# A change to a kernel

A Trainium2 kernel in raw Bass. Each change is traced through the code before it is run; then its result is given, and at the end why.

## The inputs

The reference program's inputs, by name, type and shape:

~~~text
L0_attn_x: float32 [2, 2048, 256]
L0_attn_ln_g: float32 [256]
L0_attn_ln_b: float32 [256]
L0_attn_W_in: float32 [256, 1024]
L0_attn_conv_w: float32 [512, 1, 4]
L0_attn_conv_b: float32 [512]
L0_attn_W_b: float32 [512, 16]
L0_attn_W_c: float32 [512, 16]
L0_attn_W_delta: float32 [512, 512]
L0_attn_b_delta: float32 [512]
L0_attn_log_A: float32 [512, 16]
L0_attn_Dp: float32 [512]
L0_attn_W_out: float32 [512, 256]
L0_ffn_rW1: float32 [256, 512]
L0_ffn_rb1: float32 [512]
L0_ffn_rW2: float32 [512, 4]
L0_ffn_rb2: float32 [4]
L0_ffn_We1: float32 [4, 256, 1024]
L0_ffn_be1: float32 [4, 1024]
L0_ffn_We2: float32 [4, 1024, 256]
L0_ffn_be2: float32 [4, 256]
L1_attn_Wq: float32 [256, 256]
L1_attn_bq: float32 [256]
L1_attn_Wk: float32 [256, 256]
L1_attn_bk: float32 [256]
L1_attn_Wv: float32 [256, 256]
L1_attn_bv: float32 [256]
L1_attn_Wo: float32 [256, 256]
L1_attn_bo: float32 [256]
L1_attn_Wqs: float32 [3, 16]
L1_attn_bqs: float32 [3]
L1_attn_Wks: float32 [3, 16]
L1_attn_bks: float32 [3]
L1_attn_Wvs: float32 [3, 16]
L1_attn_bvs: float32 [3]
L1_attn_temp: float32 []
L1_ffn_W1: float32 [256, 1024]
L1_ffn_b1: float32 [1024]
L1_ffn_W2: float32 [1024, 256]
L1_ffn_b2: float32 [256]
~~~

## The kernel

This version passes the check below. Parts that the changes do not touch are left out, as marked.

~~~python
from contextlib import ExitStack
import numpy as np
import concourse.bass as bass
from concourse import mybir
F32 = mybir.dt.float32
BF16 = mybir.dt.bfloat16
I32 = mybir.dt.int32
ALU = mybir.AluOpType
ACT = mybir.ActivationFunctionType
AX = mybir.AxisListType
P = 128
B, L, D = 2, 2048, 256
TOK = B * L
CH = 512
NCH = TOK // CH
CB = L // CH
TT = CH // P
# ... lines 18 to 21 left out
TAPS = 4
NE = 4
RB = 2 * D // P
HB = 4 * D // P
NH = 16
HD = D // NH
C3 = 3
# ... lines 29 to 34 stand in the diff
        engine.wait_ge(semaphore, value)
def wait_alone(engine, passed, semaphore, value):
    at_least(engine, semaphore, value)
    engine.sem_inc(passed, 1)
def layer_norm(nc, dve, steps, c, src, dst, tmp, passed):
    done = [0]
    def step(last, alone=False):
        last.then_inc(steps, 1)
        done[0] += 1
        if alone:
            wait_alone(dve, passed, steps, c * LN_STEPS + done[0])
        else:
            dve.wait_ge(steps, c * LN_STEPS + done[0])
    stats, mv, ve, half, seed, r, t = tmp
    n = src.shape[1]
    for i in range(n):
        last = nc.vector.bn_stats(stats[:, i, :], src[:, i, :])
    step(last, alone=True)
    for i in range(n):
        last = nc.vector.bn_aggr(mv[:, i, :], stats[:, i, :])
    step(last)
    step(nc.vector.tensor_scalar(ve, mv[:, :, 1], EPS, None, ALU.add))
    step(nc.vector.tensor_scalar(half, ve, -0.5, None, ALU.mult))
    step(nc.vector.tensor_scalar(seed, ve.bitcast(I32), 1, None, ALU.logical_shift_right))
    step(nc.vector.tensor_scalar(r.bitcast(I32), seed, -1.0, float(RSQRT_SEED), ALU.mult, ALU.add))
    for _ in range(3):
        step(nc.vector.tensor_tensor(t, r, r, ALU.mult))
        step(nc.vector.tensor_tensor(t, t, half, ALU.mult))
        step(nc.vector.scalar_tensor_tensor(r, t, 1.5, r, ALU.add, ALU.mult))
    for i in range(n):
        last = nc.vector.tensor_scalar(dst[:, i, :], src[:, i, :], mv[:, i, 0:1], r[:, i:i + 1],
# ... lines 66 to 71 stand in the diff
            sb(name + "_seed", [P, TT], I32)[:], sb(name + "_r", [P, TT])[:],
            sb(name + "_t", [P, TT])[:])
SLOT_OF_DOWN = [7, 8, 9, 10, 11, 12, 15, 16]
DOWN_BANK = [4, 5, 4, 5, 4, 4, 5, 4]
DOWN_AFTER = [None, None, 0, 1, 2, 4, 3, 5]
SLOT_OF_UP = [6, 7, 8, 9, 10, 11, 13, 14]
C_RING = 2
def mamba_moe_qkv(nc, a, scr, chunks=NCH):
    with ExitStack() as ctx:
        def sb(name, shape, dt=F32):
            return ctx.enter_context(nc.sbuf_tensor(name, shape, dt))
# ... lines 83 to 90 left out
        cols = sb("cols", [P, a["cols"].shape[1]])
        neg_a = sb("neg_a", [P, NS * DB])
        r_w1 = sb("r_w1", [P, KD, RB * P])
        r_w2 = sb("r_w2", [P, RB, NE])
        r_b2 = sb("r_b2", [P, NE])
        e_w1 = sb("e_w1", [P, 2, KD, HB * P])
        e_w2 = sb("e_w2", [P, 2, HB, D])
        e_b2 = sb("e_b2", [NE, D])
# ... lines 99 to 107 left out
        xn_tok = sb("xn_tok", [P, TT, D])
# ... lines 109 to 125 left out
        x1_tok = sb("x1_tok", [P, TT, D])
        x2_tok = sb("x2_tok", [P, TT, D])
        x1T = sb("x1T", [P, KD, CH])
        lg = sb("lg", [P, TT, NE])
        lmax = sb("lmax", [P, TT])
        lexp = sb("lexp", [P, TT, NE])
        prob = sb("prob", [P, TT, NE])
        beats = sb("beats", [P, NE, TT, NE])
        rank = sb("rank", [P, TT, NE])
        cw = sb("cw", [P, TT, NE])
        cwT = sb("cwT", [NE, TT, P])
        hid = sb("hid", [P, HB, CH])
        rh = hid[:, 0:RB, :]
        x2T = x1T
        vT = hid[:, 0:2, :]
        v_tok = hid[:, 6:8, :].rearrange("p a (s n) -> p (a s) n", n=D)
        q_f = sb("q_f", [P, KD, CH])
        k_f = sb("k_f", [P, KD, CH])
        bc_rest = q_f[0:6 * NS, 0, :]
        bc_mid = q_f[0:6 * NS, 1, :].bitcast(BF16)[:, 0:CH]
        cr = soft[0:CX, 0:2, :]
        kb_f = cr[0:NH, 1, :]
        xc = hid[0:CX, 4:6, :]
# ... lines 149 to 154 stand in the diff
            soft_ready delta_ready du_ready bc_steps b_mm c_stored decay_ready bx_ready h_ready state_kept
# ... lines 156 to 162 stand in the diff
        c_loaded = [sem(f"c_loaded{i}") for i in range(C_RING)]
        w1_loaded = [sem("w1_loaded0"), sem("w1_loaded1")]
        w2_loaded = [sem("w2_loaded0"), sem("w2_loaded1")]
        order = [("router", i) for i in range(RB)] + [("logits", 0)]
        order += [("up", 0, i) for i in range(HB)] + [("cwT", i) for i in range(2)]
        order += [("up", 1, i) for i in range(HB)] + [("base", i) for i in range(2)]
        order += [("up", e, i) for e in (2, 3) for i in range(HB)]
# ... lines 170 to 195 left out
        def inside(c):
            return not isinstance(c, int) or 0 <= c < chunks
# ... lines 198 to 204 left out
                    (temp[:], a["temp"])]
        W_MAMBA = 16 * len(mamba_loads)
        W_MOE = 16 * (len(moe_loads) + len(moe_rows))
        @block.sync
        def _(sp):
            def load_x(c):
                at_least(sp, s["xn_turned"], c)
# ... lines 212 to 218 stand in the diff
                at_least(sp, s["hc_ready"], c * NS + n - C_RING + 1)
                sp.dma_start(c_sb[:, n % C_RING, :], scr["c"][bass.ds(c * NS + n, 1), :].partition_broadcast(P))\
                    .then_inc(c_loaded[n % C_RING], 16)
            def store_c(c):
                sp.wait_ge(s["bc_copied"], c + 1)
                sp.dma_start(scr["c"][bass.ds(c * NS, NS), :], bc_f[NS:2 * NS, :]).then_inc(s["c_stored"], 16)
            def load_w1(c, e):
                if e >= 2:
                    wait_full(sp, c, ("up", e - 2, HB - 1))
                elif not isinstance(c, int) or c > 0:
                    wait_full(sp, c - 1, ("up", e + 2, HB - 1))
                sp.dma_start(e_w1[:, e % 2], a["e_w1"][:, e]).then_inc(w1_loaded[e % 2], 16)
            def load_w2(c, e):
                at_least(sp, s["down_mm"], c * 2 * NE + 2 * (e - 2) + 2)
# ... lines 233 to 239 stand in the diff
                tok = bass.ds(c * CH, CH)
                for pair in range(2):
                    wait_read(sp, c, ("v_tok", pair))
                    sp.sem_inc(s["passed_sp"], 1)
                sp.dma_start(scr["v"][tok, :].rearrange("(s p) n -> p s n", p=P), v_tok)\
                    .then_inc(s["v_stored"], 16)
            def store_parts(c, i, name):
                wait_alone(sp, s["passed_sp"], s["parts_steps"], c * 8 + 4 * i + 4)
                for m in range(KD):
                    rows = bass.ds((c // CB) * D + m * P, P)
                    sp.dma_start(scr[name][rows, bass.ds(c % CB, 1), :, :].rearrange("p o i t -> p (o i) t"),
                                 parts[:, :, m, :]).then_inc(s[name + "_stored"], 16)
            def store_kb(c):
                wait_alone(sp, s["passed_sp"], s["kb_steps"], c * 5 + 5)
                sp.dma_start(scr["kb"][bass.ds((c // CB) * NH, NH), bass.ds(c % CB, 1), :, :]
                             .rearrange("p o i t -> p (o i) t"), kb_parts[:]).then_inc(s["kb_stored"], 16)
            def iteration(i):
                f, m, q = i + 1, i - 1, i - 2
                for n in range(NS):
                    if inside(i) and n + 2 < NS:
                        load_c(i, n + 2)
                    if n == 1 and inside(m):
                        load_w2(m, 1)
                    if n == 2 and inside(m):
                        load_residual(m)
                    if n == 2 and inside(q):
                        store_x2(q)
                    if n == 4 and inside(q):
                        store_v(q)
                    if n == 7 and inside(i + 2):
                        load_x(i + 2)
                    if n == 8 and inside(q):
                        store_parts(q, 0, "q")
                    if n in (8, 10) and inside(m):
                        load_w1(m, 2 + (n - 8) // 2)
# ... lines 275 to 286 left out
                    if n == 15 and inside(f):
                        wait_alone(sp, s["passed_sp"], s["c_stored"], 16 * (f + 1))
# ... lines 289 to 299 left out
            for t, src in moe_rows:
                sp.dma_start(t, src.partition_broadcast(P)).then_inc(s["w_moe"], 16)
# ... lines 302 to 307 left out
        @block.tensor
        def _(pe):
            mm = nc.tensor.matmul
            def broadcast(c, n):
                if n == 0:
                    pe.wait_ge(s["bc_steps"], c * 5 + 5)
                at_least(pe, s["bx_ready"], 2 * (c * NS + n - 1))
# ... lines 315 to 321 stand in the diff
                        last = nc.tensor.transpose(ps[:, 4 + k, i * P:(i + 1) * P],
                                                   xn_tok[:, i, k * P:(k + 1) * P], ident[:])
                last.then_inc(s["xn_turned"], 1)
            def project_x(c, blocks):
                for e in blocks:
                    if e < 2:
                        pe.wait_ge(s["xnT_ready"], c * KD + KD)
# ... lines 329 to 361 left out
            def project_out(c):
                pe.wait_ge(s["g_ready"], c + 1)
                at_least(pe, s["abs_ready"], (c + 2) * DB if not isinstance(c, int) or c + 2 <= chunks
                         else chunks * DB)
                at_least(pe, s["down_read"], c * 2 * NE)
                for i in (2, 3, 0, 1):
                    o = ps[:, 4 + i // 2, (i % 2) * D:(i % 2 + 1) * D]
                    for m in range(DB):
                        last = mm(o, g[:, m, i * P:(i + 1) * P], w_out[:, m, :],
# ... lines 371 to 377 stand in the diff
                                                   x1_tok[:, i, k * P:(k + 1) * P], ident[:])
                last.then_inc(s["x1_turned"], 1)
            def router(c):
                pe.wait_ge(s["x1T_ready"], c + 1)
                for i in range(RB):
                    wait_free(pe, c, ("router", i))
                    for k in range(KD):
# ... lines 385 to 389 left out
                for i in range(TT):
                    for k in range(RB):
                        last = mm(bank(("logits", 0))[:, i * NE:(i + 1) * NE],
# ... lines 393 to 395 left out
            def turn_weights(c):
                pe.wait_ge(s["router_steps"], c * 8 + 8)
                for j in range(2):
                    wait_free(pe, c, ("cwT", j))
                    for i in range(2):
                        last = nc.tensor.transpose(bank(("cwT", j))[0:NE, i * P:(i + 1) * P],
# ... lines 402 to 420 left out
            def down(c, e, pair):
# ... lines 422 to 429 left out
                if DOWN_AFTER[at] is not None:
                    pe.wait_ge(s["down_read"], c * 2 * NE + DOWN_AFTER[at] + 1)
# ... lines 432 to 434 left out
                for i in range(2):
                    for k in range(HB):
                        last = mm(ps[:, DOWN_BANK[at], i * D:(i + 1) * D],
                                  hid[:, k, (2 * pair + i) * P:(2 * pair + i + 1) * P],
                                  e_w2[:, e % 2, k, :], start=k == 0, stop=k == HB - 1)
                last.then_inc(s["down_mm"], 1)
            def project(c, key, w, rhs, rows=P):
                wait_free(pe, c, key)
                for k in range(KD):
                    last = mm(bank(key)[0:rows], w[:, k, :], rhs[:, k, :],
# ... lines 445 to 451 stand in the diff
                        last = nc.tensor.transpose(bank(("x2T", k))[:, i * P:(i + 1) * P],
                                                   x2_tok[:, i, k * P:(k + 1) * P], ident[:])
                    full(last, ("x2T", k))
            def project_v(c):
                wait_read(pe, c, ("x2T", 0))
                wait_read(pe, c, ("x2T", 1))
# ... lines 458 to 481 left out
            def add_keys(c, i):
# ... lines 483 to 489 left out
                at_least(pe, s["down_read"], (c + 1) * 2 * NE)
# ... lines 491 to 493 left out
            def key_bias(c, i):
                pe.wait_ge(s["kadd_read"], (c + 1) * KD)
                if inside(i - 1):
                    pe.wait_ge(s["down_read"], (i - 1) * 2 * NE + 1)
                pe.sem_inc(s["passed_pe"], 1)
                mm(ps[0:NH, 4, :], bqs[:], cr[:, 0, :], start=True, stop=True).then_inc(s["kb_mm"], 1)
            def iteration(i):
# ... lines 501 to 503 left out
                for n in range(NS):
                    if n == 0 and inside(q):
                        down(q, NE - 1, 1)
# ... lines 507 to 532 left out
                    if n == 12 and inside(f):
                        if inside(m):
                            pe.wait_ge(s["down_read"], m * 2 * NE + 4)
# ... lines 536 to 540 left out
                    if inside(m):
# ... lines 542 to 544 left out
                        for j in range(2 * NE):
# ... lines 546 to 553 left out
                    if n in (13, 14) and inside(f):
                        if n == 13 and inside(m):
                            pe.wait_ge(s["down_read"], m * 2 * NE + 6)
                        project_delta(f, 2 * (n - 13) + 1)
                    if n == 8 and inside(q):
                        key_bias(q, i)
                    if inside(i) and n + 2 < NS:
                        broadcast(i, n + 2)
# ... lines 562 to 568 stand in the diff
            fn = nc.scalar.activation
            def decays(c, n):
                for m in range(DB):
                    if n == 0 and m == 0:
                        act.wait_ge(s["delta_ready"], (c + 1) * 2)
                    at_least(act, s["h_ready"], (c * NS + n - 2) * DB + m + 1)
                    fn(decay[:, n % 2, m, :], delta[:, m, :], ACT.Exp,
                       scale=neg_a[:, n * DB + m:n * DB + m + 1]).then_inc(s["decay_ready"], 1)
            def y_begin(c):
                at_least(act, s["g_ready"], c)
                act.wait_ge(s["xb_ready"], (c + 1) * DB)
                for m in range(DB):
                    fn(y[:, m, :], xb[:, m, :], ACT.Copy, scale=col("d_skip", m)).then_inc(s["y_begun"], 1)
# ... lines 582 to 586 left out
            def copy_xn(c):
                act.wait_ge(s["xn_turned"], c + 1)
                at_least(act, s["z_mm"], c * DB)
                for k in range(KD):
                    fn(xnT[:, k, :], ps[:, 4 + k, :], ACT.Identity, scale=col("ln_g", k), bias=col("ln_b", k))\
                        .then_inc(s["xnT_ready"], 1)
            def copy_x(c, blocks):
# ... lines 594 to 596 left out
                for e in blocks:
                    act.wait_ge(s["xbr_mm"], c * DB + e + 1)
                    fn(x_br[:, e, TAPS - 1:], ps[:, 4 + e % 2, :], ACT.Copy).then_inc(s["xbr_copied"], 1)
                    fn(xb[:, e, :], ps[:, 4 + e % 2, :], ACT.Identity, scale=col("conv_w", (TAPS - 1) * DB + e),
# ... lines 601 to 610 left out
            def copy_delta(c, m):
# ... lines 612 to 616 left out
                src = ps[:, 5 - m % 2, :]
                fn(pre[:, m, :], src, ACT.Identity, bias=col("b_delta", m)).then_inc(s["pre_ready"], 1)
                fn(soft[:, m, :], src, ACT.Abs, bias=col("b_delta", m)).then_inc(s["abs_ready"], 1)
            def softplus(c):
                act.wait_ge(s["abs_ready"], (c + 1) * DB)
                for i in range(2):
                    half = slice(2 * i, 2 * i + 2)
                    fn(soft[:, half], soft[:, half], ACT.Exp, scale=-1.0).then_inc(s["soft_ready"], 1)
# ... lines 625 to 631 left out
            def gelu(c, key, dst, bias):
                wait_full(act, c, key)
                read(fn(dst, bank(key), ACT.Gelu, bias=bias), key)
# ... lines 635 to 641 left out
            def ups(c, e, half):
# ... lines 643 to 646 left out
                for i in range(4 * half, 4 * half + 4):
                    gelu(c, ("up", e, i), hid[:, i, :], col("e_b1", e * HB + i))
            def copy_v(c):
                at_least(act, s["down_mm"], (c + 1) * 2 * NE)
# ... lines 651 to 656 left out
            def copy_qk(c):
# ... lines 658 to 662 left out
                for j, (name, dst) in enumerate((("q", q_f), ("k", k_f))):
                    at_least(act, s["parts_steps"], 8 * c - 4 + 4 * j)
                    for m in range(KD):
                        wait_full(act, c, (name, m))
                        read(fn(dst[:, m, :], bank((name, m)), ACT.Identity,
                                bias=col("b" + name, m)), (name, m))
            def copy_cross(c):
                act.wait_ge(s["delta_ready"], 2 * (c + 3) if not isinstance(c, int) else 2 * min(c + 3, chunks))
                for i in range(4):
                    wait_full(act, c, ("cross", i))
                    dst = cr[:, i // 2, :] if i % 2 == 0 else xc[:, i // 2, :]
                    read(fn(dst, bank(("cross", i))[0:CX], ACT.Identity, bias=xcols[:, i:i + 1]), ("cross", i))
            def scale_bias(c):
                act.wait_ge(s["kb_mm"], c + 1)
                act.wait_ge(s["cross_steps"], c * 3 + 3)
                fn(kb_f, ps[0:NH, 4, :], ACT.Copy, scale=temp[0:NH, :]).then_inc(s["kb_scaled"], 1)
            def iteration(i):
# ... lines 680 to 682 left out
                for n in range(NS):
# ... lines 684 to 719 left out
                    if inside(m):
                        for j in range(2 * NE):
                            if n == SLOT_OF_UP[j]:
                                ups(m, j // 2, j % 2)
                    if n in (13, 14) and inside(f):
                        copy_delta(f, 2 * (n - 13) + 1)
                    if n == 8 and inside(q):
                        scale_bias(q)
                    if n == 15 and inside(f):
# ... lines 729 to 743 stand in the diff
                dve.wait_ge(s["delta_ready"], 2 * c)
                v.tensor_scalar(x_br[:, :, 0:TAPS - 1], x_br[:, :, CH:], keep, None, ALU.mult)\
                    .then_inc(s["halo_put"], 1)
            def conv(c, pair):
                for tap in range(TAPS - 1):
                    for j in range(2):
                        e = 2 * pair + j
# ... lines 751 to 757 left out
                        v.scalar_tensor_tensor(xb[:, e, :], x_br[:, e, tap:tap + CH], col("conv_w", tap * DB + e),
                                               xb[:, e, :], ALU.mult, ALU.add).then_inc(s["conv_steps"], 1)
            def split_bc(c):
# ... lines 761 to 766 left out
                v.tensor_tensor(bc_rest, bc_f[:], bc3[:], ALU.subtract).then_inc(steps, 1)
# ... lines 768 to 771 left out
                v.tensor_tensor(bc3[4 * NS:, :], bc_rest[4 * NS:, :], bc_mid[4 * NS:, :],
                                ALU.subtract).then_inc(steps, 1)
            def deltas(c):
                at_least(dve, s["decay_ready"], c * NS * DB)
                for i in range(2):
# ... lines 777 to 780 left out
                    v.scalar_tensor_tensor(delta[:, half], pre[:, half], 0.0, soft[:, half],
                                           ALU.max, ALU.add).then_inc(s["delta_ready"], 1)
                at_least(dve, s["bx_ready"], c * NS * 2)
                for i in range(2):
                    half = slice(2 * i, 2 * i + 2)
                    dve.wait_ge(s["delta_ready"], c * 2 + i + 1)
                    v.tensor_tensor(du[:, half], delta[:, half], xb[:, half], ALU.mult)\
                        .then_inc(s["du_ready"], 1)
            def b_times(c, n, half):
# ... lines 790 to 794 left out
                v.tensor_tensor(ps[:, 0:2, :], du[:, 2 * half:2 * half + 2],
                                ps[:, 2 + n % 2:3 + n % 2, :].to_broadcast([P, 2, CH]), ALU.mult)\
                    .then_inc(s["bx_ready"], 1)
            def scans(c, n, half):
                if half == 0:
                    at_least(dve, s["y_added"], c * NS + n - 1)
                for m in (2 * half, 2 * half + 1):
# ... lines 802 to 804 left out
                    v.tensor_tensor_scan(h[:, n % 2, m, :], decay[:, n % 2, m, :], ps[:, m % 2, :],
                                         state[:, n, m:m + 1], ALU.mult, ALU.add)\
                        .then_inc(s["h_ready"], 1)
            def keep_state(c, n):
                keep = cols[:, bass.ds(COL_AT["keep"] + c + 1, 1)]
                dve.wait_ge(s["h_ready"], (c * NS + n + 1) * DB)
                v.tensor_tensor(state[:, n, :], h[:, n % 2, :, CH - 1], keep.to_broadcast([P, DB]), ALU.mult)\
                    .then_inc(s["state_kept"], 1)
            def gated(c):
# ... lines 814 to 828 stand in the diff
                read(v.tensor_tensor(lg[:], bank(("logits", 0))[:, 0:TT * NE].rearrange("p (s e) -> p s e", e=NE),
                                     r_b2[:].unsqueeze(1).to_broadcast([P, TT, NE]), ALU.add), ("logits", 0))
                wait_read(dve, c, ("logits", 0))
                v.tensor_reduce(lmax[:], lg[:], AX.X, ALU.max).then_inc(steps, 1)
                dve.wait_ge(steps, c * 8 + 1)
                v.tensor_tensor(lg[:], lg[:], lmax[:].unsqueeze(2).to_broadcast([P, TT, NE]),
                                ALU.subtract).then_inc(steps, 1)
            def weigh(c):
                steps = s["router_steps"]
                dve.wait_ge(s["lexp_ready"], c + 1)
                v.tensor_reduce(lmax[:], lexp[:], AX.X, ALU.add).then_inc(steps, 1)
# ... lines 840 to 842 left out
                v.tensor_tensor(prob[:], lexp[:], lmax[:].unsqueeze(2).to_broadcast([P, TT, NE]),
                                ALU.mult).then_inc(steps, 1)
                dve.wait_ge(steps, c * 8 + 5)
                for j in range(NE):
                    for lo, hi, op in ((0, j, ALU.is_gt), (j + 1, NE, ALU.is_ge)):
                        if hi > lo:
                            last = v.tensor_tensor(beats[:, j, :, lo:hi],
# ... lines 850 to 853 left out
                v.tensor_reduce(rank[:], beats[:].rearrange("p j s e -> p s e j"), AX.X, ALU.add)\
                    .then_inc(steps, 1)
                dve.wait_ge(steps, c * 8 + 7)
                v.scalar_tensor_tensor(cw[:], rank[:], 2.0, prob[:], ALU.is_lt, ALU.mult)\
                    .then_inc(steps, 1)
            def turned_weights(c):
                for j in range(2):
                    wait_full(dve, c, ("cwT", j))
                    read(v.tensor_copy(cwT[:, 2 * j:2 * j + 2, :].rearrange("e s p -> e (s p)"),
                                       bank(("cwT", j))[0:NE, 0:2 * P]), ("cwT", j))
            def base(c):
                dve.wait_ge(s["down_read"], c * 2 * NE + 2)
                for j in range(2):
                    wait_full(dve, c, ("base", j))
                    rows = x1_tok[:, 2 * j:2 * j + 2, :].rearrange("p s n -> p (s n)")
                    read(v.tensor_tensor(rows, bank(("base", j)), rows, ALU.add), ("base", j))
            def down(c, e, pair):
                at = 2 * e + pair
                dve.wait_ge(s["down_mm"], c * 2 * NE + at + 1)
                if e == 0:
                    dve.wait_ge(s["x1_turned"], c + 1)
                elif e == 1:
                    wait_read(dve, c, ("base", pair))
                else:
                    dve.wait_ge(s["down_read"], c * 2 * NE + at - 1)
                for i in range(2):
                    t = 2 * pair + i
                    last = v.scalar_tensor_tensor(x1_tok[:, t, :], ps[:, DOWN_BANK[at], i * D:(i + 1) * D],
# ... lines 882 to 895 stand in the diff
                steps = s["cross_steps"]
                for i in range(2):
                    v.tensor_tensor(cr[:, i, :], cr[:, i, :], xc[:, i, :], ALU.mult).then_inc(steps, 1)
                dve.wait_ge(steps, c * 3 + 2)
                v.tensor_tensor(cr[:, 0, :], cr[:, 0, :], cr[:, 1, :], ALU.subtract).then_inc(steps, 1)
            def keys(c):
                for m in range(KD):
                    dve.wait_ge(s["kadd_mm"], c * KD + m + 1)
                    v.tensor_tensor(k_f[:, m, :], ps[:, 4 + m, :], k_f[:, m, :], ALU.add)\
                        .then_inc(s["kadd_read"], 1)
                for m in range(KD):
                    dve.wait_ge(s["kadd_read"], c * KD + m + 1)
                    v.tensor_scalar(k_f[:, m, :], k_f[:, m, :], temp[:, 0:1], None, ALU.mult)\
                        .then_inc(s["k_steps"], 1)
            def split_bias(c):
                dve.wait_ge(s["kb_scaled"], c + 1)
                at_least(dve, s["kb_stored"], 16 * c)
# ... lines 913 to 915 left out
                v.tensor_tensor(kb_f, kb_f, part[0], ALU.subtract).then_inc(steps, 1)
# ... lines 917 to 919 left out
                v.tensor_tensor(part[2], kb_f, part[1], ALU.subtract).then_inc(steps, 2)
            def iteration(i):
                f, m, q = i + 1, i - 1, i - 2
                if isinstance(i, int) and i == 1:
                    dve.wait_ge(s["w_moe"], W_MOE)
                for n in range(NS):
                    if inside(i):
                        b_times(i, n, 0)
# ... lines 928 to 933 stand in the diff
                        logits(m)
                    if n == 7 and inside(q):
                        keys(q)
                    if inside(m):
                        if n == 10:
                            base(m)
                        for j in range(6):
                            if n == SLOT_OF_DOWN[j] + 1:
                                down(m, j // 2, j % 2)
                        if n == 8:
                            turned_weights(m)
                    if inside(i):
                        b_times(i, n, 1)
                        scans(i, n, 1)
                        keep_state(i, n)
# ... lines 949 to 957 stand in the diff
                        weigh(m)
                    if n in (7, 9) and inside(f):
                        conv(f, (n - 7) // 2)
# ... lines 961 to 981 stand in the diff
            def times_c(c, n):
                pool.wait_ge(c_loaded[n % C_RING], 16 * (c * (NS // C_RING) + n // C_RING + 1))
                pool.wait_ge(s["h_ready"], (c * NS + n + 1) * DB)
                pool.wait_ge(s["state_kept"], c * NS + n + 1)
                for m in range(DB):
                    last = nc.gpsimd.tensor_tensor(h[:, n % 2, m, :], h[:, n % 2, m, :],
                                                   c_sb[:, n % C_RING, :], ALU.mult)
                last.then_inc(s["hc_ready"], 1)
            def add_y(c, n):
# ... lines 991 to 995 left out
                for m in range(DB):
                    last = nc.gpsimd.tensor_tensor(y[:, m, :], y[:, m, :], h[:, n % 2, m, :], ALU.add)
                last.then_inc(s["y_added"], 1)
            def split(c, i, src, part):
                steps, at = s["parts_steps"], c * 8 + 4 * i
                if part == 0:
                    if i == 0:
                        wait_read(pool, c, ("q", 0))
                        wait_read(pool, c, ("q", 1))
                        wait_alone(pool, s["passed_pool"], s["k_stored"], 32 * c)
                    else:
                        pool.wait_ge(s["k_steps"], KD * c + KD)
                        wait_alone(pool, s["passed_pool"], s["q_stored"], 32 * c + 32)
                    nc.gpsimd.tensor_copy(parts[:, 0], src).then_inc(steps, 1)
                elif part == 1:
                    pool.wait_ge(steps, at + 1)
                    nc.gpsimd.tensor_tensor(src, src, parts[:, 0], ALU.subtract).then_inc(steps, 1)
                elif part == 2:
                    wait_alone(pool, s["passed_pool"], steps, at + 2)
                    nc.gpsimd.tensor_copy(parts[:, 1], src).then_inc(steps, 1)
# ... lines 1016 to 1032 stand in the diff
KT = L // P
STEP = QC
PER_HEAD = KT * STEP
PAIR = 2
S_BANKS = 3
S_BANK = [i % S_BANKS for i in range(PER_HEAD - 4)] + [0, 1, 0, 1]
M_AT = 3
# ... lines 1040 to 1071 left out
def attention_ffn(nc, a, scr, out, heads=HEADS, chunks=NCH):
    batches, quads = heads // NH, NH // ROT
    with ExitStack() as ctx:
        def sb(name, shape, dt=F32):
            return ctx.enter_context(nc.sbuf_tensor(name, shape, dt))
# ... lines 1077 to 1103 left out
        hid = sb("hid_f", [P, HB, CH])
        ysum = sb("ysum", [P, TT, D])
        y = sb("y", [P, 2, TT, D])
        ln_tmp = ln_buffers(sb, "lnf")
        ps = ctx.enter_context(nc.psum_tensor("ps2", [P, 8, CH], F32))
        names = """loads v_loaded weights setup max_mm max_read max_ready neg_steps neg_stored
            v_staged scores_mm probs_ready av_mm av_copied inv_ready
            bias_added o_staged o_turned oT_ready wo_mm r_ready ln3_steps x3_turned x3T_ready
            x3b_ready up_mm hid_ready down_mm sum_ready ln4_steps y_stored
            passed_sp passed_dve passed_pool""".split()
# ... lines 1114 to 1120 left out
        def _(sp):
            def load_stack(u, j, slots):
                if slots is not None:
                    wait_alone(sp, s["passed_sp"], s["scores_mm"], slots)
                head = u & (HEADS - 1)
                rows = bass.ds(head * HD, HD)
                for i in range(6):
                    for dst, name, part in ((qs, "q", Q_PARTS[i]), (ks, "k", K_PARTS[i])):
                        sp.dma_start(dst[i * HD:(i + 1) * HD, j, :].rearrange("p (j t) -> p j t", t=CH),
                                     scr[name][rows, :, part, :]).then_inc(stack_loaded[j], 16)
                sp.dma_start(ks[STACK:K_MAX, j, :].rearrange("p (j t) -> p j t", t=CH),
                             scr["kb"][bass.ds(head, 1), :, :, :].rearrange("o j p t -> p (o j) t"))\
                    .then_inc(stack_loaded[j], 16)
            def load_neg(u, j):
# ... lines 1135 to 1137 left out
                wait_alone(sp, s["passed_sp"], s["neg_stored"], 16 * (u + 1))
# ... lines 1139 to 1157 left out
            def load_x2(c, j):
                sp.dma_start(xr[:, j], scr["x2"][bass.ds(c * CH, CH), :].rearrange("(s p) n -> p s n", p=P))\
                    .then_inc(x2_loaded[j], 16)
            def store_y(c):
                sp.wait_ge(s["ln4_steps"], (c + 1) * LN_STEPS)
                sp.dma_start(out[bass.ds(c * CH, CH), :].rearrange("(s p) n -> p s n", p=P), ysum[:])\
# ... lines 1164 to 1166 left out
            with sp.Fori(0, chunks // 2) as r:
                for j in range(2):
                    c = 2 * r + j
                    wait_alone(sp, s["passed_sp"], s["bias_added"], c + 1)
# ... lines 1171 to 1180 left out
        def _(pe):
# ... lines 1182 to 1278 left out
            def turn_x3(c):
                pe.wait_ge(s["ln3_steps"], (c + 1) * LN_STEPS)
# ... lines 1281 to 1293 left out
            def down(c):
                pe.wait_ge(s["hid_ready"], (c + 1) * HB)
                at_least(pe, s["sum_ready"], c)
                for i in range(TT):
                    for k in range(HB):
                        last = mm(ps[:, 6 + i // 2, (i % 2) * D:(i % 2 + 1) * D],
                                  hid[:, k, i * P:(i + 1) * P], w2[:, k, :],
                                  start=k == 0, stop=k == HB - 1)
                last.then_inc(s["down_mm"], 1)
# ... lines 1303 to 1317 left out
        def _(act):
# ... lines 1319 to 1348 left out
            def hidden(c):
                at_least(act, s["down_mm"], c)
                for i in range(HB):
                    act.wait_ge(s["up_mm"], c * HB + i + 1)
                    fn(hid[:, i, :], ps[:, i % 4, :], ACT.Relu, bias=b1[:, i:i + 1])\
# ... lines 1354 to 1362 left out
        def _(dve):
# ... lines 1364 to 1376 left out
            def negate(use, side, u):
                dve.wait_ge(s["max_mm"], use + 1)
                at_least(dve, s["neg_steps"], 3 * u)
                v.tensor_scalar(neg[:], ps[0:KT, slot(side), 0:P], -1.0, None, ALU.mult)\
# ... lines 1381 to 1385 left out
                v.tensor_tensor(neg_parts[:, 1, :], neg[:], neg_parts[:, 0, :], ALU.subtract)\
                    .then_inc(s["neg_steps"], 2)
            def normalise(use, side, u, h0):
# ... lines 1389 to 1393 left out
                v.tensor_tensor(o_all[:, bass.ds(b * KT, KT), bass.ds(hd * HD, HD)]
                                .rearrange("p (g t) n -> p t g n", t=TT),
                                o[:, :, :, 0:HD],
                                inv[:].unsqueeze(3).to_broadcast([P, TT, QC, HD]), ALU.mult)\
# ... lines 1398 to 1437 left out
            def stage_o(c, chunk):
                at_least(dve, s["o_turned"], c)
                v.tensor_copy(o_tok[:], o_all[:, bass.ds(chunk * TT, TT), :]).then_inc(s["o_staged"], 1)
            def norm3(c):
# ... lines 1442 to 1445 left out
                v.tensor_tensor(x3[:], ps[:, 4:6, :].rearrange("p a (s n) -> p (a s) n", n=D),
                                x3b[:], ALU.add).then_inc(s["r_ready"], 1)
                dve.wait_ge(s["r_ready"], c + 1)
                layer_norm(nc, dve, s["ln3_steps"], c, x3[:], x3[:], ln_tmp,
                           s["passed_dve"])
            def norm4(c):
                dve.wait_ge(s["down_mm"], c + 1)
                dve.wait_ge(s["x3b_ready"], c + 1)
                at_least(dve, s["y_stored"], 16 * c)
                v.tensor_tensor(ysum[:], ps[:, 6:8, :].rearrange("p a (s n) -> p (a s) n", n=D),
                                y[:, bass.ds(c & 1, 1)].rearrange("p o s n -> p (o s) n"), ALU.add)\
                    .then_inc(s["sum_ready"], 1)
                dve.wait_ge(s["sum_ready"], c + 1)
                layer_norm(nc, dve, s["ln4_steps"], c, ysum[:],
                           ysum[:], ln_tmp, s["passed_dve"])
# ... lines 1461 to 1469 left out
        def _(pool):
            def stage(u, b, hd, j):
                free = (u - ROT + 1) * KT
                wait_alone(pool, s["passed_pool"], s["av_mm"], free)
                column = bass.ds(hd * HD, HD)
                nc.gpsimd.tensor_copy(vh[:, j, :, 0:HD],
                                      v_all[:, bass.ds(b * KT, KT), bass.ds(hd * HD, HD)])\
# ... lines 1477 to 1490 left out
            with pool.Fori(0, chunks // 2) as r:
                for j in range(2):
                    c = 2 * r + j
                    pool.wait_ge(x2_loaded[j], 16 * (r + 1))
                    nc.gpsimd.tensor_tensor(x3b[:], xr[:, j], bo[:].unsqueeze(1).to_broadcast([P, TT, D]),
                                            ALU.add).then_inc(s["bias_added"], 1)
                    pool.wait_ge(s["ln3_steps"], (c + 1) * LN_STEPS)
                    nc.gpsimd.tensor_tensor(y[:, j], x3[:], b2[:].unsqueeze(1).to_broadcast([P, TT, D]),
                                            ALU.add).then_inc(s["x3b_ready"], 1)
COL_ORDER = [("ln_g", KD), ("ln_b", KD), ("conv_w", TAPS * DB), ("conv_b", DB), ("b_delta", DB),
             ("d_skip", DB), ("r_b1", RB), ("e_b1", NE * HB), ("bq", KD), ("bk", KD), ("bv", KD),
# ... lines 1502 to 1507 left out
def lay_out(i):
    def blocks(w):
        return np.ascontiguousarray(w.reshape(-1, P, w.shape[1]).transpose(1, 0, 2))
# ... lines 1511 to 1530 left out
    a["r_b2"] = i["L0_ffn_rb2"].reshape(1, NE)
# ... lines 1532 to 1561 left out
def kernel(**inputs):
# ... lines 1563 to 1567 left out
    a = {n[3:]: nc.dram_tensor(n, w.shape, mybir.dt.from_np(w.dtype), kind="ExternalInput").ap()
         for n, w in arrays.items()}
    out = nc.dram_tensor("out_y", [TOK, D], F32, kind="ExternalOutput").ap()
    scr = {n: nc.dram_tensor("scratch_" + n, shape, dt).ap() for n, (shape, dt) in SCRATCH.items()}
# ... lines 1572 to 1575 left out
~~~

## The check

Each version is built for the chip and then run in the instruction-level simulator with its race detector on. The run must end, and the outputs must be finite and agree with the reference within bounds. A version can fail by a data race, a semaphore race, a deadlock, NaN or inf, wrong values, a read of memory that it has not written, or a refusal by the build. The simulator fills memory that was never written with NaN and refuses most reads of bytes that still belong to an earlier tile.

## Change 1, to the kernel above

~~~diff
--- before.py
+++ after.py
@@ -29,6 +29,7 @@
 CX = C3 * NH
 EPS = 1e-5
 LN_STEPS = 16
+NORM_STEPS = 3
 RSQRT_SEED = 0x5F3759DF
 def at_least(engine, semaphore, value):
     if not (isinstance(value, int) and value <= 0):
@@ -66,6 +67,22 @@
                                        ALU.subtract, ALU.mult)
     step(last)
     assert done[0] == LN_STEPS
+def norm_stats(nc, dve, steps, c, src, tmp, passed):
+    stats, mv = tmp[0], tmp[1]
+    n = src.shape[1]
+    for i in range(n):
+        last = nc.vector.bn_stats(stats[:, i, :], src[:, i, :])
+    last.then_inc(steps, 1)
+    wait_alone(dve, passed, steps, c * NORM_STEPS + 1)
+    for i in range(n):
+        last = nc.vector.bn_aggr(mv[:, i, :], stats[:, i, :])
+    last.then_inc(steps, 1)
+def norm_apply(nc, steps, src, dst, tmp):
+    mv, r = tmp[1], tmp[5]
+    for i in range(src.shape[1]):
+        last = nc.vector.tensor_scalar(dst[:, i, :], src[:, i, :], mv[:, i, 0:1], r[:, i:i + 1],
+                                       ALU.subtract, ALU.mult)
+    last.then_inc(steps, 1)
 def ln_buffers(sb, name):
     return (sb(name + "_stats", [P, TT, 6])[:], sb(name + "_mv", [P, TT, 2])[:],
             sb(name + "_ve", [P, TT])[:], sb(name + "_half", [P, TT])[:],
@@ -149,6 +166,7 @@
         parts = sb("parts", [P, 3, KD, CH], BF16)
         kb_parts = sb("kb_parts", [NH, 3, CH], BF16)
         ln_tmp = ln_buffers(sb, "ln")
+        powers = sb("powers", [P, 2, TT])
         ps = ctx.enter_context(nc.psum_tensor("ps1", [P, 8, CH], F32))
         names = """w_mamba w_moe setup_dve x_loaded residual_loaded ln0_steps xn_turned xnT_ready xbr_mm xbr_copied
             tap_ready conv_steps halo_put xb_ready z_mm gate_ready delta_mm bc_mm bc_copied pre_ready abs_ready
@@ -156,7 +174,7 @@
             hc_ready y_begun y_added g_ready out_mm r_ready ln1_steps x1_turned x1T_ready router_steps lexp_ready
             down_mm down_read ln2_steps k_steps cross_steps kadd_mm kadd_read kb_mm kb_scaled kb_steps
             parts_steps x2_stored v_stored
-            q_stored k_stored kb_stored neg_ready passed_sp passed_pe passed_dve passed_pool""".split()
+            q_stored k_stored kb_stored neg_ready powers_set ln0_scaled ln1_scaled ln2_scaled passed_sp passed_pe passed_dve passed_pool""".split()
         s = {n: sem(n) for n in names}
         side_full = [sem("side_full0"), sem("side_full1")]
         side_free = [sem("side_free0"), sem("side_free1")]
@@ -212,7 +230,7 @@
                 sp.dma_start(xn_tok[:], a["x"][bass.ds(c * CH, CH), :].rearrange("(s p) n -> p s n", p=P))\
                     .then_inc(s["x_loaded"], 16)
             def load_residual(c):
-                at_least(sp, s["ln2_steps"], c * LN_STEPS)
+                at_least(sp, s["ln2_steps"], c * NORM_STEPS)
                 sp.dma_start(x1_tok[:], a["x"][bass.ds(c * CH, CH), :].rearrange("(s p) n -> p s n", p=P))\
                     .then_inc(s["residual_loaded"], 16)
             def load_c(c, n):
@@ -233,7 +251,7 @@
                 sp.dma_start(e_w2[:, e % 2], a["e_w2"][:, e]).then_inc(w2_loaded[e % 2], 16)
             def store_x2(c):
                 tok = bass.ds(c * CH, CH)
-                sp.wait_ge(s["ln2_steps"], (c + 1) * LN_STEPS)
+                sp.wait_ge(s["ln2_steps"], (c + 1) * NORM_STEPS)
                 sp.dma_start(scr["x2"][tok, :].rearrange("(s p) n -> p s n", p=P), x2_tok[:])\
                     .then_inc(s["x2_stored"], 16)
             def store_v(c):
@@ -315,7 +333,7 @@
                 mm(ps[:, 2 + n % 2, :], sel[:, n:n + 1].to_broadcast([6 * NS, P]), bc3[:], start=True, stop=True)\
                     .then_inc(s["b_mm"], 1)
             def turn_xn(c):
-                pe.wait_ge(s["ln0_steps"], (c + 1) * LN_STEPS)
+                pe.wait_ge(s["ln0_steps"], (c + 1) * NORM_STEPS)
                 at_least(pe, s["gate_ready"], c * DB)
                 for k in range(KD):
                     for i in range(TT):
@@ -371,7 +389,7 @@
                                   start=m == 0, stop=m == DB - 1)
                 last.then_inc(s["out_mm"], 1)
             def turn_x1(c):
-                pe.wait_ge(s["ln1_steps"], (c + 1) * LN_STEPS)
+                pe.wait_ge(s["ln1_steps"], (c + 1) * NORM_STEPS)
                 for k in range(KD):
                     for i in range(TT):
                         last = nc.tensor.transpose(ps[:, 4 + k, i * P:(i + 1) * P],
@@ -445,7 +463,7 @@
                               start=k == 0, stop=k == KD - 1)
                 full(last, key)
             def turn_x2(c):
-                pe.wait_ge(s["ln2_steps"], (c + 1) * LN_STEPS)
+                pe.wait_ge(s["ln2_steps"], (c + 1) * NORM_STEPS)
                 for k in range(KD):
                     wait_free(pe, c, ("x2T", k))
                     for i in range(TT):
@@ -562,7 +580,7 @@
                     if inside(f) and n + 2 >= NS:
                         broadcast(f, n + 2 - NS)
             pe.wait_ge(s["w_mamba"], W_MAMBA)
-            pe.wait_ge(s["setup_dve"], 6)
+            pe.wait_ge(s["setup_dve"], 5)
             iterations(pe, iteration)
         @block.scalar
         def _(act):
@@ -729,15 +747,17 @@
                         softplus(f)
             act.wait_ge(s["w_mamba"], W_MAMBA)
             fn(neg_a[:], neg_a[:], ACT.Exp).then_inc(s["neg_ready"], 1)
-            act.wait_ge(s["setup_dve"], 6)
+            act.wait_ge(s["setup_dve"], 5)
             iterations(act, iteration)
         @block.vector
         def _(dve):
             v = nc.vector
-            def norm0(c):
+            def norm0_stats(c):
                 dve.wait_ge(s["x_loaded"], 16 * (c + 1))
-                layer_norm(nc, dve, s["ln0_steps"], c, xn_tok[:], xn_tok[:], ln_tmp,
-                           s["passed_dve"])
+                norm_stats(nc, dve, s["ln0_steps"], c, xn_tok[:], ln_tmp, s["passed_dve"])
+            def norm0_apply(c):
+                dve.wait_ge(s["ln0_scaled"], 2 * c + 2)
+                norm_apply(nc, s["ln0_steps"], xn_tok[:], xn_tok[:], ln_tmp)
             def halo(c):
                 keep = cols[:, bass.ds(COL_AT["keep"] + c, 1)]
                 dve.wait_ge(s["conv_steps"], c * (TAPS - 1) * DB)
@@ -814,15 +834,17 @@
                 dve.wait_ge(s["y_added"], (c + 1) * NS)
                 dve.wait_ge(s["gate_ready"], (c + 1) * DB)
                 v.tensor_tensor(g[:], y[:], gate[:], ALU.mult).then_inc(s["g_ready"], 1)
-            def norm1(c):
+            def norm1_stats(c):
                 dve.wait_ge(s["out_mm"], c + 1)
                 dve.wait_ge(s["residual_loaded"], 16 * (c + 1))
                 v.scalar_tensor_tensor(x1_tok[:], x1_tok[:], 2.0,
                                        ps[:, 4:6, :].rearrange("p a (s n) -> p (a s) n", n=D),
                                        ALU.mult, ALU.add).then_inc(s["r_ready"], 1)
                 dve.wait_ge(s["r_ready"], c + 1)
-                layer_norm(nc, dve, s["ln1_steps"], c, x1_tok[:], x1_tok[:], ln_tmp,
-                           s["passed_dve"])
+                norm_stats(nc, dve, s["ln1_steps"], c, x1_tok[:], ln_tmp, s["passed_dve"])
+            def norm1_apply(c):
+                dve.wait_ge(s["ln1_scaled"], 2 * c + 2)
+                norm_apply(nc, s["ln1_steps"], x1_tok[:], x1_tok[:], ln_tmp)
             def logits(c):
                 steps = s["router_steps"]
                 wait_full(dve, c, ("logits", 0))
@@ -882,14 +904,16 @@
                                                   cw[:, t, e:e + 1], x1_tok[:, t, :],
                                                   ALU.mult, ALU.add)
                 last.then_inc(s["down_read"], 1)
-            def norm2(c):
+            def norm2_stats(c):
                 dve.wait_ge(s["down_read"], (c + 1) * 2 * NE)
+                norm_stats(nc, dve, s["ln2_steps"], c, x1_tok[:], ln_tmp, s["passed_dve"])
+            def norm2_apply(c):
+                dve.wait_ge(s["ln2_scaled"], 2 * c + 2)
                 at_least(dve, s["x2_stored"], 16 * c)
                 if not isinstance(c, int) or c > 0:
                     for k in range(KD):
                         wait_full(dve, c - 1, ("x2T", k))
-                layer_norm(nc, dve, s["ln2_steps"], c, x1_tok[:], x2_tok[:], ln_tmp,
-                           s["passed_dve"])
+                norm_apply(nc, s["ln2_steps"], x1_tok[:], x2_tok[:], ln_tmp)
             def crossed(c):
                 for i in range(4):
                     wait_read(dve, c, ("cross", i))
@@ -928,6 +952,12 @@
                         scans(i, n, 0)
                     if n < 2 and inside(q):
                         down(q, NE - 1, n)
+                    if n == 1 and inside(q):
+                        norm2_stats(q)
+                    if n == 2 and inside(m):
+                        norm1_stats(m)
+                    if n == 12 and inside(i + 2):
+                        norm0_stats(i + 2)
                     if n == 5 and inside(q):
                         crossed(q)
                     if n == 6 and inside(m):
@@ -949,9 +979,9 @@
                     if n == 0 and inside(m):
                         gated(m)
                     if n == 1 and inside(q):
-                        norm2(q)
+                        norm2_apply(q)
                     if n == 2 and inside(m):
-                        norm1(m)
+                        norm1_apply(m)
                     if n == 3 and inside(f) and inside(i):
                         halo(f)
                     if n == 6 and inside(m):
@@ -961,21 +991,24 @@
                     if n == 9 and inside(q):
                         split_bias(q)
                     if n == 12 and inside(i + 2):
-                        norm0(i + 2)
+                        norm0_apply(i + 2)
                     if n == 13 and inside(f):
                         split_bc(f)
                     if n == 15 and inside(f):
                         deltas(f)
             v.memset(x_br[:, :, 0:TAPS - 1], 0.0).then_inc(s["halo_put"], 1)
             v.memset(state[:], 0.0).then_inc(s["setup_dve"], 1)
-            v.memset(beats[:], 0.0).then_inc(s["setup_dve"], 2)
+            v.memset(beats[:], 0.0).then_inc(s["setup_dve"], 1)
+            v.memset(powers[:, 0], EPS).then_inc(s["powers_set"], 1)
+            v.memset(powers[:, 1], -0.5).then_inc(s["powers_set"], 1)
             dve.wait_ge(s["w_mamba"], W_MAMBA)
             v.tensor_copy(sel[:], part_rows[:])\
                 .then_inc(s["setup_dve"], 2)
             dve.wait_ge(s["neg_ready"], 1)
             v.tensor_scalar(neg_a[:], neg_a[:], -1.0, None, ALU.mult).then_inc(s["setup_dve"], 1)
-            dve.wait_ge(s["setup_dve"], 6)
-            norm0(0)
+            dve.wait_ge(s["setup_dve"], 5)
+            norm0_stats(0)
+            norm0_apply(0)
             iterations(dve, iteration)
         @block.gpsimd
         def _(pool):
@@ -1016,17 +1049,33 @@
                 else:
                     pool.wait_ge(steps, at + 3)
                     nc.gpsimd.tensor_tensor(parts[:, 2], src, parts[:, 1], ALU.subtract).then_inc(steps, 1)
+            def scale(name, c):
+                pool.wait_ge(s[name + "_steps"], c * NORM_STEPS + 2)
+                nc.gpsimd.tensor_tensor(ln_tmp[2], ln_tmp[1][:, :, 1], powers[:, 0], ALU.add)\
+                    .then_inc(s[name + "_scaled"], 1)
+                pool.wait_ge(s[name + "_scaled"], c * 2 + 1)
+                nc.gpsimd.tensor_tensor(ln_tmp[5], ln_tmp[2], powers[:, 1], ALU.pow)\
+                    .then_inc(s[name + "_scaled"], 1)
             def iteration(i):
-                q = i - 2
+                m, q = i - 1, i - 2
                 for n in range(NS):
                     if inside(i):
                         times_c(i, n)
+                    if n == 0 and inside(q):
+                        scale("ln2", q)
+                    if n == 1 and inside(m):
+                        scale("ln1", m)
+                    if n == 11 and inside(i + 2):
+                        scale("ln0", i + 2)
+                    if inside(i):
                         add_y(i, n)
                     if 4 <= n < 8 and inside(q):
                         split(q, 0, q_f[:], n - 4)
                     if 9 <= n < 13 and inside(q):
                         split(q, 1, k_f[:], n - 9)
-            pool.wait_ge(s["setup_dve"], 6)
+            pool.wait_ge(s["powers_set"], 2)
+            scale("ln0", 0)
+            pool.wait_ge(s["setup_dve"], 5)
             iterations(pool, iteration)
 HEADS = B * NH
 QC = L // CH
~~~

### Trace

1. The hunks in order.
   - `NORM_STEPS = 3` is new; `norm_stats` and `norm_apply` are added over `ln_tmp[0]`, `[1]`, `[5]` (stats, mv, r).
   - `powers` [P, 2, TT] is allocated in SBUF: 32 bytes per partition.
   - Semaphores `powers_set`, `ln0_scaled`, `ln1_scaled` and `ln2_scaled` are added.
   - SP waits in `load_residual` and `store_x2`, and PE waits in `turn_xn`, `turn_x1` and `turn_x2`, now count by `NORM_STEPS`.
   - `setup_dve` totals go from 6 to 5 on PE, ACT, DVE and Pool.
   - DVE: `norm0`, `norm1` and `norm2` are split into stats and apply. Stats run between the two scan halves of slots 12, 2 and 1; apply keeps the old place.
   - DVE setup: the `beats` memset increments by 1, and two memsets fill `powers`.
   - Pool: `scale` computes `(var + EPS) ** -0.5` between `times_c` and `add_y` in slots 0, 1 and 11.

2. Counts per normalisation. `norm_stats` increments after the last bn_stats and after the last bn_aggr; `norm_apply` increments once: 3. For chunk 0 the stats wait is 1, Pool waits for 2, and consumers wait for 3. For chunk 7 they are 22, 23 and 24. `scale` increments `_scaled` twice, and apply waits for `2 * c + 2`. These agree. The waits printed for ln0, ln1 and ln2 on SP and PE are all converted; `attention_ffn` keeps `layer_norm` and `LN_STEPS`.

3. Setup. `setup_dve` receives 1 (state), 1 (beats), 2 (sel) and 1 (neg_a), which is 5, matching all four waits. `neg_ready` comes from ACT before ACT's own wait for 5, so there is no cycle. Pool waits `powers_set` 2, raised by both memsets, before reading `powers`. EPS goes into half 0 and -0.5 into half 1, so every element read has a writer.

4. Operands of `scale`. Both instructions take SBUF fp32 inputs of shape [P, TT]; `ln_tmp[1][:, :, 1]` has step 2. No PSUM is touched, so the rule that GpSimd cannot access PSUM is kept. Is `ALU.pow` accepted in a GpSimd tensor_tensor? The Trainium skill does not say. That stays a small uncertainty about the build. Numerically, variance plus EPS is positive, so the power is finite.

5. Could Pool overwrite `r` or `ve` while an earlier apply still reads? For successive ln0 chunks, the wait `c * NORM_STEPS + 2` counts past the `3 * c` that includes the previous apply. The second Pool instruction waits for the first through `_scaled`, which orders the write and read of `ln_tmp[2]`. Across names, Pool waits on a later DVE bn_aggr than the earlier apply; VectorE's queue is strict FIFO by the Trainium skill's PSUM page. What remains is the detector's view of completion, to be weighed only if these trips are reached.

6. Prologue. Pool enters `scale("ln0", 0)`, waiting for `ln0_steps` 2. DVE issues `norm0_stats(0)` after `setup_dve` 5, needing only `x_loaded` 16 and its own steps. Then `norm0_apply(0)` waits `ln0_scaled` 2. Pool reaches this before its `setup_dve` wait, and nothing in the DVE setup needs Pool. It closes.

7. Slot 12 against Pool's slot 11, i = 0. Pool runs `times_c(0, 11)`, `scale("ln0", 2)`, `add_y(0, 11)`. DVE reaches `norm0_stats(2)` after `scans(0, 12, 0)`, whose wait is `y_added` ≥ 11, meaning `add_y` of slots 0 to 10. Those precede the scale. `x_loaded` 48 comes from SP's `load_x(2)` at slot 7, behind `load_c(0, 9)`, which waits `hc_ready` ≥ 9 - 2 + 1 = 8. `times_c` of slots 0 to 7 provides that with no dependence on slot 12. No cycle here.

8. Slot 1 against Pool's slot 0, i = 2, q = 0. DVE's `scans(2, 1, 0)` waits `y_added` ≥ 32, all from earlier iterations. Then `down(0, 3, 1)` and `norm2_stats(0)` follow, and Pool's scale can be released before `add_y(2, 0)`. On the DVE and Pool sides alone this is safe.

9. Slot 2 against Pool's slot 1, first at i = 1, m = 0. Does everything `norm1_stats(0)` waits for lie outside the part it now precedes? It quotes `dve.wait_ge(s["out_mm"], c + 1)` and `dve.wait_ge(s["residual_loaded"], 16 * (c + 1))`, so `residual_loaded` ≥ 16 is needed.

10. Producer of `residual_loaded`. SP's iteration has `if n == 2 and inside(m): load_residual(m)`. At the head of the same trip stands `if inside(i) and n + 2 < NS: load_c(i, n + 2)`. So at n = 2 SP first does `load_c(1, 4)`, with the wait `at_least(sp, s["hc_ready"], c * NS + n - C_RING + 1)`: 16 + 4 - 2 + 1 = 19. The residual load stands behind that wait on the same in-order stream.

11. Producer of `hc_ready` 19. `times_c` increments once per slot: 16 in iteration 0, then 17 and 18 from `times_c(1, 0)` and `times_c(1, 1)`. The nineteenth is `times_c(1, 2)`, which waits `h_ready` ≥ (16 + 2 + 1) * DB and `state_kept` ≥ 19. The last of these counts come from `scans(1, 2, 1)` and `keep_state(1, 2)`.

12. Position of those on DVE. In slot 2 the order is `b_times(1, 2, 0)`, `scans(1, 2, 0)`, then the new `norm1_stats(0)`, and only later `b_times(i, n, 1)`, `scans(i, n, 1)`, `keep_state(i, n)`. So DVE waits for `residual_loaded` 16 before the second half of slot 2. The circle is: DVE on the residual, SP on `hc_ready` 19, Pool's `times_c(1, 2)` on DVE's second half.

13. A second circle through Pool. Even if the DVE halves were elsewhere, `scale("ln1", 0)` sits in Pool's slot 1, ahead of `times_c(1, 2)`. It waits `ln1_steps` ≥ 2, which `norm1_stats(0)` gives only after the residual. Either circle suffices.

14. Could anything break it? In the version before, `norm1` came after `keep_state` of slot 2, so `hc_ready` 19 could be reached first and SP could go on to `load_residual`. An earlier call of `load_residual(0)` in an omitted SP line would add a second 16 for the chunk, contradicting the count of one load per chunk in `16 * (c + 1)`. The wait value 19 is positive, so `at_least` does not skip it. The circle holds for chunk 0 on every schedule, because each link is program order on one engine or a semaphore wait.

15. Does anything fail earlier? Iterations before i = 1 have `m` outside the range, so only ln0 runs, and steps 6 and 7 find it ordered. The only prior risk is a build refusal of `pow` on GpSimd, which nothing printed supports. NaN is not expected, as each buffer used in ln0 is written before it is read.

16. Weighing. The certain fault is the circular wait among DVE, SP and Pool in slot 2 of iteration 1, met before any ln1 or ln2 result exists. The cross-name reuse of `r` is only a possible concern and comes later. The forecast is a hang, with a small chance of a build refusal.

Verdict before the run: it deadlocks (chance of passing: 3 in 100).

### Result

The version deadlocked.

~~~text
DeadlockException: Deadlock detected!
simulate(): machine quiescent with 33 timeline(s) still parked — deadlock:
  core 0 I-126: parked on SemWait { wait: SyncWait { sync_type: semaphore, id: 131, ant_name: Some("hc_ready"), wait_mode: sem_ge_imm, wait_value: Some(19), wait_reg: None }, receive_overhead_ns: 0 }
  core 0 I-4279: parked on SemWait { wait: SyncWait { sync_type: semaphore, id: 129, ant_name: Some("h_ready"), wait_mode: sem_ge_imm, wait_value: Some(75), wait_reg: None }, receive_overhead_ns: 8 }
  core 0 I-6744: parked on SemWait { wait: SyncWait { sync_type: semaphore, id: 104, ant_name: Some("residual_loaded"), wait_mode: sem_ge_imm, wait_value: Some(16), wait_reg: None }, receive_overhead_ns: 7 }
[cut]
~~~

## Trying a fix

Steps 9 to 12 found it: `residual_loaded` 16 is `norm1_stats(0)` on DVE, `hc_ready` 19 is SP's `load_c(1, 4)`, and `h_ready` 75 is `decays(1, 4)` missing slot 2's second half. The list is cut. SP must issue the residual before that load, which opens step 13's circle too.

~~~diff
--- before.py
+++ after.py
@@ -275,10 +275,10 @@
                 f, m, q = i + 1, i - 1, i - 2
                 for n in range(NS):
+                    if n == 2 and inside(m):
+                        load_residual(m)
                     if inside(i) and n + 2 < NS:
                         load_c(i, n + 2)
                     if n == 1 and inside(m):
                         load_w2(m, 1)
-                    if n == 2 and inside(m):
-                        load_residual(m)
                     if n == 2 and inside(q):
                         store_x2(q)
~~~

Before the residual, SP now needs only `hc_ready` 18 from slot 1, and `times_c(1, 1)` precedes Pool's `scale("ln1", 0)`. Later residuals wait for `norm2_apply` in DVE's slot 1, which needs nothing from SP's slot 2. Counts and space are unchanged. The first runs of ln1 and ln2 may still show a hidden race over the shared `r` or a wait in a left-out line; each later bn_aggr orders that reuse, so a pass is likely. Chance of passing: 86 in 100.

The patched version passed the check.

The pass confirms that the circle is gone and that no race or second wait shows in the check; the patched version was not run on a chip. The patch cures the fault and keeps the whole change. It gives up some freedom: from i = 2 on, `load_c(i, 4)` also queues behind the `ln2_steps` wait of `load_residual`. Giving 75 to `decays(1, 4)` stays likely, since left-out lines may also wait on `h_ready`.

## Why change 1 failed

The rule comes from the code: each engine takes its stream in order, so a wait must not need work queued behind it. Before the change, `norm1` followed `keep_state` of the same slot and Pool had no wait on `ln1_steps`, so SP could get past `load_c` first. A chip would hang too: the waits are unsatisfiable, a cause the Trainium skill lists under "Debugging Trainium Hangs".

The trace in hindsight. The forecast was right. Steps 10 to 13 decided it, and they hold: the count on `hc_ready`, and both circles, through DVE's second half and through Pool's `scale`. The bystander waiting on `h_ready` is not in the trace; its value fits DVE stopping between the halves. Step 4's doubt about `ALU.pow` on Pool is settled for the build and simulator, since the patched version keeps it. Step 5's doubt about reusing `r` across names is likewise settled for the detector only. Step 14 handled omitted SP lines by the one-load-per-chunk count.

To carry over. When a wait is moved earlier in one engine's stream, or a new waiting step is put into another's, find the call that produces the awaited value and check that the waits ahead of it on its own queue need nothing, directly or through other engines, that is queued behind the moved or new wait.
